# A change to a kernel

A Trainium2 kernel in raw Bass. Each change is traced through the code before it is run; then its result is given, and at the end why.

## The inputs

From the reference program:

~~~python
kernel_name = 'mk_xattn_seq_d1_seqx_r4_9a088f'
~~~

The reference program's inputs, by name, type and shape:

~~~text
x: float32 [2, 1024, 256]
ctx_768: float32 [2, 64, 192]
L0_xattn_ln1_g: float32 [256]
L0_xattn_ln1_b: float32 [256]
L0_xattn_ln2_g: float32 [256]
L0_xattn_ln2_b: float32 [256]
L0_xattn_ln3_g: float32 [256]
L0_xattn_ln3_b: float32 [256]
L0_xattn_sa_wq: float32 [256, 1024]
L0_xattn_sa_wk: float32 [256, 1024]
L0_xattn_sa_wv: float32 [256, 1024]
L0_xattn_sa_wo: float32 [1024, 256]
L0_xattn_sa_bo: float32 [256]
L0_xattn_ca_wq: float32 [256, 1024]
L0_xattn_ca_wk: float32 [192, 1024]
L0_xattn_ca_wv: float32 [192, 1024]
L0_xattn_ca_wo: float32 [1024, 256]
L0_xattn_ca_bo: float32 [256]
L0_xattn_ff_w1: float32 [256, 2048]
L0_xattn_ff_b1: float32 [2048]
L0_xattn_ff_w2: float32 [1024, 256]
L0_xattn_ff_b2: float32 [256]
~~~

## The kernel

This version passes the check below. Parts that the changes do not touch are left out, as marked.

~~~python
from contextlib import ExitStack
import concourse.bass as bass
from concourse import mybir
F32 = mybir.dt.float32
F32R = mybir.dt.float32r
ALU = mybir.AluOpType
ACT = mybir.ActivationFunctionType
AX = mybir.AxisListType.X
ds = bass.ds
P = 128
BANK = 512
EPS = 1e-5
def build_block(nc, x, cond, ln1_g, ln1_b, ln2_g, ln2_b, ln3_g, ln3_b, sa_wq, sa_wk, sa_wv, sa_wo, sa_bo,
                ca_wq, ca_wk, ca_wv, ca_wo, ca_bo, ff_w1, ff_b1, ff_w2, ff_b2, out):
    B, S, D = x.shape
    T, DC = cond.shape[1:]
    DA = sa_wq.shape[1]
    FF = ff_w2.shape[0]
    DH = 64
    NH = DA // DH
    NP = NH // 2
    NT = S // P
    KD = D // P
    NF = FF // P
    UP = 4
    NU = NP * UP
    UT = 4
    NPT = 4
    SCALE = float(DH) ** -0.5
    assert (B, S, D, T, DC, DA, FF) == (2, 1024, 256, 64, 192, 1024, 1024)
    with ExitStack() as ctx:
        def sb(name, shape, dt=F32):
            return ctx.enter_context(nc.sbuf_tensor(name, shape, dt))
        def sem(name):
            return ctx.enter_context(nc.semaphore(name))
        X = sb("X", [P, NT, D])
        hT = [sb("hT_hi", [P, KD, S], F32R), sb("hT_lo", [P, KD, S], F32R)]
        PR = sb("PR", [P, 2, UT, S])
        PT = [sb("PT_hi", [P, NPT, BANK], F32R), sb("PT_lo", [P, NPT, BANK], F32R)]
        QKT = sb("QKT", [P, 4, S], F32R)
        QKS = sb("QKS", [P, 6, S], F32R)
        VS = [sb(f"VS{h}", [P, NT, P], F32R) for h in range(2)]
        VX = sb("VX", [P, NT, P], F32R)
        WV_hi = sb("WV_hi", [P, KD, DA], F32R)
        OT = [sb("OT_hi", [P, BANK], F32R), sb("OT_lo", [P, BANK], F32R)]
# ... lines 46 to 51 left out
        ident = sb("ident", [P, P])
# ... lines 53 to 68 left out
        M_d = nc.dram_tensor("scratch_m", [2, B, P, KD, DA], F32, kind="Internal").ap()
        VW_d = nc.dram_tensor("scratch_vw", [2, B, P, NP, D], F32, kind="Internal").ap()
        V_d = nc.dram_tensor("scratch_v", [NH, P, NT, P], F32, kind="Internal").ap()
        SC = [ctx.enter_context(nc.psum_tensor(f"SC{i}", [P, 2 * BANK], F32)) for i in range(2)]
        TP = [ctx.enter_context(nc.psum_tensor(f"TP{i}", [P, BANK], F32)) for i in range(2)]
        PV = ctx.enter_context(nc.psum_tensor("PV", [P, BANK], F32))
        MISC = ctx.enter_context(nc.psum_tensor("MISC", [P, BANK], F32))
# ... lines 76 to 83 left out
        E = [PR[:, 1, i, :] for i in range(4)]
        G = [PR[:, 0, i, 0:BANK] for i in range(2)]
        U32 = [PR[:, 0, 2 + i, 0:BANK] for i in range(2)]
        WV = [WV_hi, QKS[:, 4:6, :]]
        vstage = [VS[0][:, :, :], VS[1][:, :, :], VX[:, :, :], QKS[:, 3, :].rearrange("p (k c) -> p k c", c=P)]
        NV = 2 * NT
# ... lines 90 to 92 left out
        m_x = sem("m_x"); m_out = sem("m_out"); m_cst = sem("m_cst"); m_cnd = sem("m_cnd")
        m_kv = sem("m_kv"); m_caq = sem("m_caq"); m_cao = sem("m_cao"); m_scr = [sem(f"m_scr{i}") for i in range(4)]
        m_w = sem("m_w"); m_wo = [sem("m_wo0"), sem("m_wo1")]; m_f = [sem("m_f0"), sem("m_f1")]
        m_qk = [sem("m_qk0"), sem("m_qk1")]; m_v = [sem("m_v0"), sem("m_v1")]
        m_m = sem("m_m"); m_vw = sem("m_vw")
        waited = sem("waited")
        p_id = sem("p_id"); p_blk = sem("p_blk")
        p_w = sem("p_w"); p_wo = [sem("p_wo0"), sem("p_wo1")]; p_f = sem("p_f"); p_wh = sem("p_wh")
# ... lines 101 to 104 left out
        s_sc = sem("s_sc"); d_max = sem("d_max"); a_exp = sem("a_exp"); d_rd = sem("d_rd")
        s_pt = sem("s_pt"); a_ph = sem("a_ph"); d_pl = sem("d_pl"); s_pv = sem("s_pv")
# ... lines 107 to 114 left out
        TERMS = [(0, 0), (0, 1), (1, 0)]
        PROJ = [("q", 0), ("k", 0), ("k", 1), ("q", 1)]
        NQ = len(PROJ)
        CHUNKS = 16
        def wait_apart(eng, signal, value):
            eng.wait_ge(signal, value)
            eng.sem_inc(waited, 1)
        block = ctx.enter_context(nc.Block())
        @block.sync
        def _(sp):
            def move(to, of, signal):
                sp.dma_start(to.bitcast(F32), of.bitcast(F32)).then_inc(signal, 16)
            def load_w(p):
                for m, w in enumerate((sa_wq, sa_wk)):
                    sp.dma_start(w_raw[:, m, :, :], w.rearrange("(k p) n -> p k n", p=P)[:, :, ds(p * P, P)])\
                      .then_inc(m_w, 16)
            def load_wo(h, p):
                for half in range(2):
                    sp.dma_start(wo_raw[h][64 * half:64 * half + 64, :], sa_wo[ds(p * P + 64 * h, 64), :])\
                      .then_inc(m_wo[h], 16)
            def place_qk(h):
                r = slice(64 * h, 64 * h + 64)
                for slot, (top, bottom) in enumerate(((0, 1), (2, 2), (3, 3))):
                    move(QKS[0:64, 3 * h + slot, :], QKT[r, top, :], m_qk[h])
                    move(QKS[64:128, 3 * h + slot, :], QKT[r, bottom, :], m_qk[h])
            def load_v(h, p):
                move(VS[h][:, :, :], V_d[ds(2 * p + h, 1)].rearrange("a p k c -> p (a k) c"), m_v[h])
            cw = lambda w: (w[0:P, :], w[P:DC, :])
# ... lines 143 to 169 left out
            with sp.Fori(0, B) as b:
                sp.wait_ge(s_pre, 25)
                sp.dma_start(X[:, :, :], x[ds(b, 1), :, :].rearrange("a (t p) d -> p (a t) d", p=P)).then_inc(m_x, 16)
                def moves(p, first, last):
                    g, U0 = b * NP + p, b * NU + p * UP
                    if not last:
                        wait_apart(sp, p_w, g + 2)
                        load_w_next(p)
                    if not first:
                        wait_apart(sp, s_pv, NT * U0)
                        load_v(1, p)
                    wait_apart(sp, p_wo[1], g + 1)
                    load_wo_next(1, p)
                    wait_apart(sp, p_wo[0], g + 1)
                    load_wo_next(0, p)
                    if last:
                        return
                    wait_apart(sp, d_qkv, NQ * (g + 1) + 4)
                    wait_apart(sp, s_sc, UT * (U0 + 2))
                    place_qk(0)
                    wait_apart(sp, s_sc, UT * (U0 + 4))
                    place_qk(1)
                    wait_apart(sp, s_pv, NT * (U0 + 2))
                    load_v(0, p + 1)
                def load_w_next(p):
                    nxt = p + 2
                    load_w(nxt if isinstance(nxt, int) and nxt < NP else (nxt % NP if isinstance(nxt, int) else nxt))
                def load_wo_next(h, p):
                    nxt = p + 1
                    load_wo(h, nxt % NP if isinstance(nxt, int) else nxt)
                wait_apart(sp, d_qkv, NQ * (b * NP) + NQ)
                place_qk(0)
                for i in range(NV):
                    wait_apart(sp, d_v, b * NV + i + 1)
                    move(V_d[8 * (i % 2):8 * (i % 2) + 8, :, i // 2, :].rearrange("h p c -> p h c"), vstage[i % 4], m_vst[i % 4])
                for i in range(4):
                    wait_apart(sp, m_vst[i], 16 * (NV // 4) * (b + 1))
                load_v(0, 0)
                load_v(1, 0)
                place_qk(1)
                wait_apart(sp, p_w, b * NP + 1)
                load_w(1)
                moves(0, True, False)
# ... lines 213 to 216 left out
                for i in range(NPT):
                    sp.wait_ge(m_scr[i], 64 * (16 // NPT))
                for h in range(2):
                    wait_apart(sp, m_qk[h], 96 * (b + 1) * NP)
                for l in range(2):
                    move(Mx[l], M_d[l, ds(b, 1)].rearrange("a p k n -> p (a k) n"), m_m)
                wait_apart(sp, s_sc, UT * NU * (b + 1))
                for l in range(2):
                    move(VWx[l], VW_d[l, ds(b, 1)].rearrange("a p n d -> p (a n) d"), m_vw)
# ... lines 226 to 231 left out
        def _(pool):
            def split(raw, hi, lo, count):
                nc.gpsimd.tensor_copy(hi, raw).then_inc(p_wh, 1)
                pool.wait_ge(p_wh, count)
                return nc.gpsimd.tensor_tensor(lo, raw, hi.bitcast(F32), ALU.subtract)
            nc.gpsimd.memset(ident[:, :], 0.0).then_inc(p_id, 1)
            pool.wait_ge(p_id, 1)
            nc.gpsimd.affine_select(out=ident[:, :], in_=ident[:, :], compare_op=ALU.not_equal, fill=1.0,
# ... lines 240 to 244 left out
            def load_chunk(c):
                stage = f_raw[:, c % 2, :]
                if c < 4:
                    dma = pool.dma_start(stage, sa_wv[P * (c // 2):P * (c // 2 + 1), BANK * (c % 2):BANK * (c % 2 + 1)])
                elif c < 12:
                    k, n = (c - 4) // 4, (c - 4) % 4
                    dma = pool.dma_start(stage, ff_w1[P * k:P * (k + 1), BANK * n:BANK * (n + 1)])
                else:
                    dma = pool.dma_start(stage.rearrange("p (f d) -> p f d", d=D),
                                         ff_w2[2 * P * (c - 12):2 * P * (c - 11), :].rearrange("(f p) d -> p f d", p=P))
                dma.then_inc(m_f[c % 2], 16)
            def chunk(l, c):
                if c < 4:
                    return WV[l][:, c // 2, BANK * (c % 2):BANK * (c % 2 + 1)]
                if c < 12:
                    return W1[l][:, (c - 4) // 4, BANK * ((c - 4) % 4):BANK * ((c - 4) % 4 + 1)]
                return W2[l][:, 2 * (c - 12):2 * (c - 11), :].rearrange("p f d -> p (f d)")
# ... lines 262 to 271 left out
            with pool.Fori(0, B) as b:
                def add_bias(i):
                    pool.wait_ge(d_z, NT * (3 * b + i + 1))
                    if i == 0:
                        pool.wait_ge(m_cst, 16 * 10)
                    nc.gpsimd.tensor_tensor(X[:, :, :], X[:, :, :],
                                            bias_row[:, i:i + 1, :].to_broadcast([P, NT, D]), ALU.add).then_inc(p_xb, 1)
                def split_wo(h, p, count):
                    g = b * NP + p
                    pool.wait_ge(m_wo[h], 32 * (g + 1))
                    if not (isinstance(p, int) and p == 0):
                        wait_apart(pool, s_op, 2 * UP * g - 4 * (1 - h))
                    else:
                        wait_apart(pool, d_z, NT * (3 * b + 1))
                    split(wo_raw[h][:, :], wo_s[h][0][:, :], wo_s[h][1][:, :], count).then_inc(p_wo[h], 1)
                def split_w(p, count):
                    g = b * NP + p
                    pool.wait_ge(m_w, 32 * (g + 1))
                    wait_apart(pool, s_qkv, NQ * g)
                    split(w_raw[:, :, :, :], w_s[0][:, :, :, :], w_s[1][:, :, :, :], count).then_inc(p_w, 1)
                per_b = 3 * NP + 4
# ... lines 293 to 303 left out
                pool.wait_ge(m_w, 32 * ((b + 1) * NP + 1))
                wait_apart(pool, s_qkv, NQ * (b + 1) * NP)
                split(w_raw[:, :, :, :], w_s[0][:, :, :, :], w_s[1][:, :, :, :], base + 3 * NP).then_inc(p_w, 1)
                add_bias(1)
                for t in range(NT):
                    C = b * NT + t
# ... lines 310 to 321 left out
        def _(pe):
# ... lines 323 to 359 left out
            def transpose_h(L):
                for n in range(4):
                    r, k = n // 2, n % 2
                    pe.wait_ge(d_z, NT * L + 4 * r + 4)
                    for i in range(4):
                        last = nc.tensor.transpose(SC[r][:, k * BANK + i * P:k * BANK + (i + 1) * P],
                                                   z[:, 4 * r + i, k * P:(k + 1) * P], ident[:, :])
                    last.then_inc(s_tr, 1)
            with pe.Fori(0, B) as b:
                def project(n, bank):
                    kind, half = PROJ[n]
                    m = "qk".index(kind)
                    for c, (l, r) in enumerate(TERMS):
                        for k in range(KD):
                            last = mm(bank[:, :], w_s[l][:, m, k, :], hT[r][:, k, half * BANK:(half + 1) * BANK],
                                      start=(c == 0 and k == 0), stop=(c == 2 and k == KD - 1))
                    last.then_inc(s_qkv, 1)
                def scores(tau):
                    h, qt = tau // 8 % 2, tau % 8
                    for half in range(2):
                        for l in range(2):
                            last = mm(SC[tau % 2][:, half * BANK:(half + 1) * BANK], QKS[:, 3 * h, qt * P:(qt + 1) * P],
                                      QKS[:, 3 * h + 1 + l, half * BANK:(half + 1) * BANK], start=(l == 0), stop=(l == 1))
                    last.then_inc(s_sc, 1)
                def attend(U, s, j):
                    h = s // 2
                    pe.wait_ge(d_pl, NT * U + j + 1)
                    for l in range(2):
                        last = mm(PV[:, :], VS[h][:, j, :], PT[l][:, j % NPT, :], start=(j == 0 and l == 0),
                                  stop=(j == NT - 1 and l == 1))
                    last.then_inc(s_pv, 1)
                def project_out(U, h, k):
                    for i in (2 * k, 2 * k + 1):
                        for c, (l, r) in enumerate(TERMS):
                            last = mm(MISC[:, D * (i % 2):D * (i % 2) + D], OT[l][:, i * P:(i + 1) * P],
                                      wo_s[h][r][:, :], start=(c == 0), stop=(c == 2))
                    last.then_inc(s_op, 1)
# ... lines 397 to 409 left out
                                      start=(c == 0 and k == 0), stop=(c == 2 and k == KD - 1))
                    last.then_inc(s_v, 1)
                pe.wait_ge(d_v, NV * (b + 1))
                pe.wait_ge(m_qk[0], 96 * (b * NP + 1))
                for tau in range(5):
                    if tau >= 2:
                        pe.wait_ge(a_exp, UT * NU * b + tau - 1)
                    scores(tau)
                def pair(p, first, last):
                    g, U0 = b * NP + p, b * NU + p * UP
                    for s in range(UP):
                        U = U0 + s
                        for j in range(NT):
                            if j == 0:
                                pe.wait_ge(a_exp, UT * U + UT)
                            if not (first and s == 0 and j < 2):
                                pe.wait_ge(d_pl, NT * U + j - 1)
                            for i in range(UT):
                                tr = nc.tensor.transpose(TP[j % 2][:, i * P:(i + 1) * P],
                                                         PR[:, s % 2, i, j * P:(j + 1) * P], ident[:, :])
                            tr.then_inc(s_pt, 1)
                            if j < 3 and not (first and s == 0):
                                attend(U - 1, (s - 1) % UP, j + 5)
                            if j == 4:
                                if s == 0:
                                    pe.wait_ge(m_v[0], 16 * (g + 1))
                                if s == 2:
                                    pe.wait_ge(m_v[1], 16 * (g + 1))
                                if not (first and s == 0):
                                    pe.wait_ge(d_ol, U)
                                attend(U, s, 0)
                            if j >= 4:
                                attend(U, s, j - 3)
                            tau = UT * s + 5 + j // 2
                            if j % 2 == 0 and not (last and tau >= 16):
                                pe.wait_ge(a_exp, UT * U0 + tau - 1)
                                if tau == 8:
                                    pe.wait_ge(m_qk[1], 96 * (g + 1))
                                if tau == 16:
                                    pe.wait_ge(m_qk[0], 96 * (g + 2))
                                scores(tau)
                            if j in (1, 3) and s < 2 and not last:
                                n = 2 * s + j // 2
                                if n == 0:
                                    pe.wait_ge(p_w, g + 2)
                                if j == 3 or (first and s < 2):
                                    pe.wait_ge(d_qkv, NQ * (g + 1) + n)
                                else:
                                    pe.wait_ge(d_x, 2 * U - 2)
                                project(n, MISC)
                            if j in (5, 7) and not (first and s == 0):
                                if j == 5:
                                    pe.wait_ge(d_ol, U)
                                    if s % 2 == 1:
                                        pe.wait_ge(p_wo[s // 2], g + 1)
                                    if s < 2 and not last:
                                        pe.wait_ge(d_qkv, NQ * (g + 1) + 2 * s + 2)
                                    elif not (first and s == 1):
                                        pe.wait_ge(d_x, 2 * U - 2)
                                else:
                                    pe.wait_ge(d_x, 2 * U - 1)
                                project_out(U - 1, (s - 1) % UP // 2, (j - 5) // 2)
                pair(0, True, False)
                with pe.Fori(1, NP - 1) as p:
                    pair(p, False, False)
                pair(NP - 1, False, True)
                UE = (b + 1) * NU
                for j in range(5, 8):
                    attend(UE - 1, 3, j)
                pe.wait_ge(d_ol, UE)
                for k in range(2):
                    pe.wait_ge(d_x, 2 * UE - 2 + k)
                    project_out(UE - 1, 1, k)
                transpose_h(3 * b + 1)
                pe.wait_ge(d_hl, 4 * (3 * b + 1) + 4)
                pe.wait_ge(m_m, 32 * (b + 1))
                for t in range(NT + 3):
                    C = b * NT + t
# ... lines 488 to 521 left out
                def ff_down(F, r, f):
                    pe.wait_ge(d_ul, F + 1)
                    for i in range(4):
                        bank = ((TP[0], TP[1]), (PV, MISC))[r][i // 2]
                        for c, (l, m) in enumerate(TERMS):
                            last = mm(bank[:, D * (i % 2):D * (i % 2) + D], PT[l][:, f % NPT, i * P:(i + 1) * P],
                                      W2[m][:, f, :], start=(f == 0 and c == 0 and i % 2 == 0),
                                      stop=(f == NF - 1 and c == 2), skip_group_check=True)
                    last.then_inc(s_w2, 1)
                for r in range(2):
                    for f in range(NF + 2):
                        F = b * 2 * NF + r * NF + f
# ... lines 534 to 546 left out
        def _(act):
            for i in range(16):
                bank = SC[i // 2 % 2][:, BANK * (i % 2):BANK * (i % 2 + 1)]
                act.wait_ge(s_pre, 10 + i)
                if i >= NPT:
                    act.wait_ge(m_scr[i % NPT], 64 * (i // NPT))
                nc.scalar.copy(PT[0][:, i % NPT, :], bank).then_inc(a_pre, 1)
            for i in range(NPT):
                act.wait_ge(m_scr[i], 64 * (16 // NPT))
            with act.Fori(0, B) as b:
                def norm(L):
                    act.wait_ge(d_mv, NT * (L + 1))
                    nc.scalar.activation(sd[:, :], mv[:, :, 1], ACT.Sqrt, bias=EPS).then_inc(a_sd, 1)
                    for n in range(4):
                        r, k = n // 2, n % 2
                        act.wait_ge(d_h, 4 * L + n + 1)
                        nc.scalar.copy(hT[0][:, k, r * BANK:(r + 1) * BANK], h32[:, k, r * BANK:(r + 1) * BANK]).then_inc(a_hh, 1)
                def split_qkv(g, n, bank):
                    kind, half = PROJ[n]
                    act.wait_ge(s_qkv, NQ * g + n + 1)
                    nc.scalar.mul(QKT[:, 2 * "qk".index(kind), half * BANK:(half + 1) * BANK], bank[:, :],
                                  SCALE if kind == "q" else 1.0).then_inc(a_qkv, 1)
                def exp(U0, tau):
                    u = tau // UT
                    act.wait_ge(d_max, UT * U0 + tau + 1)
                    nc.scalar.activation(PR[:, u % 2, tau % UT, :], SC[tau % 2][:, :], ACT.Exp,
                                         bias=nmax[:, tau % 4:tau % 4 + 1],
                                         accum_out=den[:, u % 2, tau % UT:tau % UT + 1]).then_inc(a_exp, 1)
                def split_out(U, first):
                    act.wait_ge(s_pv, NT * U + NT)
                    if not first:
                        act.wait_ge(s_op, 2 * U)
                    nc.scalar.copy(OT[0][:, :], PV[:, :]).then_inc(a_oh, 1)
                norm(3 * b)
                for n in range(NQ):
                    split_qkv(b * NP, n, (MISC, PV, TP[0], TP[1])[n])
                for i in range(NV):
                    act.wait_ge(s_v, b * NV + i + 1)
                    if i >= 4:
                        act.wait_ge(m_vst[i % 4], 16 * (b * (NV // 4) + i // 4))
                    nc.scalar.copy(vstage[i % 4][:, :, 0:DH],
                                   SC[i % 4 // 2][:, BANK * (i % 2):BANK * (i % 2 + 1)].rearrange("p (h d) -> p h d", d=DH))\
# ... lines 589 to 591 left out
                def pair(p, first, last):
                    g, U0 = b * NP + p, b * NU + p * UP
                    for s in range(UP):
                        U = U0 + s
                        for j in range(NT):
                            act.wait_ge(s_pt, NT * U + j + 1)
                            if not (first and s == 0 and j < NPT):
                                act.wait_ge(s_pv, NT * U + j - NPT + 1)
                            nc.scalar.copy(PT[0][:, j % NPT, :], TP[j % 2][:, :]).then_inc(a_ph, 1)
                            tau = UT * s + 5 + j // 2
                            if j % 2 == 1 and not (last and tau >= 16):
                                if j == 7:
                                    act.wait_ge(d_rd, U + 1)
                                exp(U0, tau)
                            if j == 3 and not (first and s == 0):
                                split_out(U - 1, first and s == 1)
                            if j in (2, 4) and s < 2 and not last:
                                n = 2 * s + j // 2 - 1
                                if n == 0:
                                    act.wait_ge(m_qk[1], 96 * (g + 1))
                                    act.wait_ge(m_qk[0], 96 * (g + 1))
                                split_qkv(g + 1, n, MISC)
                pair(0, True, False)
                with act.Fori(1, NP - 1) as p:
                    pair(p, False, False)
# ... lines 617 to 619 left out
                for t in range(NT + 2):
                    C = b * NT + t
                    if t < NT:
                        act.wait_ge(d_cs, C + 1)
                        nc.scalar.activation(E[t % 4], E[t % 4], ACT.Exp).then_inc(a_ce, 1)
                    if t >= 2:
                        for k in range(2):
                            act.wait_ge(s_ct, 2 * (C - 2) + k + 1)
                            if t >= 4:
                                act.wait_ge(s_co, C - 3)
                            nc.scalar.copy(PT[0][:, (2 * (t - 2) + k) % NPT, :], TP[k][:, :]).then_inc(a_ch, 1)
                norm(3 * b + 2)
                for r in range(2):
                    for f in range(NF + 1):
                        F = b * 2 * NF + r * NF + f
                        if f < NF:
                            act.wait_ge(s_ff, F + 1)
                            if r or f >= 2:
                                act.wait_ge(d_u, F - 1)
                            nc.scalar.activation(G[f % 2], SC[f % 2][:, 0:BANK], ACT.Gelu,
                                                 bias=b1[:, NF + f:NF + f + 1]).then_inc(a_g, 1)
                        if f >= 1:
                            act.wait_ge(d_u, F)
                            if r or f - 1 >= NPT:
                                act.wait_ge(s_w2, F - NPT)
                            nc.scalar.copy(PT[0][:, (f - 1) % NPT, :], U32[(f - 1) % 2]).then_inc(a_uh, 1)
        @block.vector
        def _(dve):
            V = nc.vector
            sub = ALU.subtract
            dve.wait_ge(s_pre, 1)
            V.tensor_copy(cndT[:, 0, :], MISC[:, 0:P])
            V.tensor_copy(cndT[0:DC - P, 1, :], MISC[0:DC - P, P:2 * P]).then_inc(d_pre, 1)
            dve.wait_ge(p_blk, 2)
            for m, blk in enumerate((kblk, vblk)):
# ... lines 655 to 662 left out
            for i in range(4):
                dve.wait_ge(s_pre, 6 + i)
                V.tensor_copy(wqT[:, 2 * i:2 * i + 2, :].rearrange("p n c -> p (n c)"),
                              (TP[0], TP[1], PV, MISC)[i][:, :]).then_inc(d_pre, 1)
            for i in range(16):
                bank = SC[i // 2 % 2][:, BANK * (i % 2):BANK * (i % 2 + 1)]
                dve.wait_ge(a_pre, i + 1)
                V.tensor_tensor(PT[1][:, i % NPT, :], bank, PT[0][:, i % NPT, :].bitcast(F32), sub).then_inc(d_pre, 1)
            with dve.Fori(0, B) as b:
                def norm(L, i):
# ... lines 673 to 680 left out
                    for t in range(NT):
                        V.tensor_scalar(z[:, t, :], X[:, t, :], mv[:, t, 0:1], rs[:, t:t + 1], sub, ALU.mult).then_inc(d_z, 1)
                    for n in range(5):
                        r, k = n // 2, n % 2
# ... lines 685 to 688 left out
                        if n >= 1:
                            r, k = (n - 1) // 2, (n - 1) % 2
                            dve.wait_ge(a_hh, 4 * L + n)
                            V.tensor_tensor(hT[1][:, k, r * BANK:(r + 1) * BANK], h32[:, k, r * BANK:(r + 1) * BANK],
                                            hT[0][:, k, r * BANK:(r + 1) * BANK].bitcast(F32), sub).then_inc(d_hl, 1)
                def split_qkv(g, n, bank):
                    kind, half = PROJ[n]
                    dve.wait_ge(a_qkv, NQ * g + n + 1)
                    m, cols = 2 * "qk".index(kind), slice(half * BANK, (half + 1) * BANK)
                    V.scalar_tensor_tensor(QKT[:, m + 1, cols], bank[:, :], SCALE if kind == "q" else 1.0,
                                           QKT[:, m, cols].bitcast(F32), ALU.mult, sub).then_inc(d_qkv, 1)
                def rowmax(U0, tau, fresh):
                    dve.wait_ge(s_sc, UT * U0 + tau + 1)
                    if not fresh:
                        dve.wait_ge(a_exp, UT * U0 + tau - 3)
                    V.tensor_reduce(nmax[:, tau % 4:tau % 4 + 1], SC[tau % 2][:, :], AX, ALU.max, negate=True).then_inc(d_max, 1)
                def split_out(U):
                    dve.wait_ge(a_oh, U + 1)
                    V.tensor_tensor(OT[1][:, :], PV[:, :], OT[0][:, :].bitcast(F32), sub).then_inc(d_ol, 1)
                def add_out(U, s, k):
                    dve.wait_ge(s_op, 2 * U + k + 1)
                    for i in (2 * k, 2 * k + 1):
                        t = UT * (s % 2) + i
                        last = V.scalar_tensor_tensor(X[:, t, :], MISC[:, D * (i % 2):D * (i % 2) + D],
                                                      rden[:, s % 2, i:i + 1], X[:, t, :], ALU.mult, ALU.add)
                    last.then_inc(d_x, 1)
                dve.wait_ge(m_x, 16 * (b + 1))
                dve.wait_ge(m_cst, 160)
# ... lines 717 to 719 left out
                for i in range(NV):
                    dve.wait_ge(a_v, b * NV + i + 1)
                    V.tensor_tensor(vstage[i % 4][:, :, DH:P],
                                    SC[i % 4 // 2][:, BANK * (i % 2):BANK * (i % 2 + 1)].rearrange("p (h d) -> p h d", d=DH),
                                    vstage[i % 4][:, :, 0:DH].bitcast(F32), sub).then_inc(d_v, 1)
                for tau in range(5):
                    rowmax(b * NU, tau, tau < 4)
                dve.wait_ge(p_xb, 3 * b + 1)
                def pair(p, first, last):
                    g, U0 = b * NP + p, b * NU + p * UP
                    for s in range(UP):
                        U = U0 + s
                        for j in range(NT):
                            dve.wait_ge(a_ph, NT * U + j + 1)
                            V.tensor_tensor(PT[1][:, j % NPT, :], TP[j % 2][:, :], PT[0][:, j % NPT, :].bitcast(F32),
                                            sub).then_inc(d_pl, 1)
                            tau = UT * s + 5 + j // 2
                            if j % 2 == 0 and not (last and tau >= 16):
                                rowmax(U0, tau, False)
                            if j == 1:
                                dve.wait_ge(a_exp, UT * U + UT)
                                if not (first and s < 2):
                                    dve.wait_ge(d_x, 2 * U - 2)
                                V.reciprocal(rden[:, s % 2, :], den[:, s % 2, :]).then_inc(d_rd, 1)
                            if j == 0 and not (first and s < 2):
                                add_out(U - 2, (s - 2) % UP, 1)
                            if j == 3 and not (first and s == 0):
                                split_out(U - 1)
                            if j in (2, 4) and s < 2 and not last:
                                split_qkv(g + 1, 2 * s + j // 2 - 1, MISC)
                            if j == 6 and not (first and s == 0):
                                add_out(U - 1, (s - 1) % UP, 0)
                pair(0, True, False)
                with dve.Fori(1, NP - 1) as p:
                    pair(p, False, False)
                pair(NP - 1, False, True)
                add_out((b + 1) * NU - 2, 2, 1)
                split_out((b + 1) * NU - 1)
                for k in range(2):
                    add_out((b + 1) * NU - 1, 3, k)
                dve.wait_ge(d_x, 2 * NU * (b + 1))
                norm(3 * b + 1, 1)
                dve.wait_ge(p_xb, 3 * b + 2)
                for t in range(NT + 3):
                    C = b * NT + t
                    if t < NT:
                        ps3 = SC[t % 2][:, :].rearrange("p (h k) -> p h k", k=T)
                        bc = lambda v: v[:, t % 2, :].rearrange("p (h a) -> p h a", a=1).to_broadcast([P, NH, T])
                        dve.wait_ge(s_cs, C + 1)
                        V.tensor_reduce(cmax[:, t % 2, :], ps3, AX, ALU.max).then_inc(d_cm, 1)
                        dve.wait_ge(d_cm, C + 1)
                        if t >= 4:
                            dve.wait_ge(s_ct, 2 * (C - 3))
                        V.tensor_tensor(E[t % 4].rearrange("p (h k) -> p h k", k=T), ps3, bc(cmax), sub).then_inc(d_cs, 1)
                    if 1 <= t < NT + 1:
                        dve.wait_ge(a_ce, C)
# ... lines 776 to 781 left out
                    if 2 <= t < NT + 2:
                        for k in range(2):
                            dve.wait_ge(a_ch, 2 * (C - 2) + k + 1)
                            slot = (2 * (t - 2) + k) % NPT
                            V.tensor_tensor(PT[1][:, slot, :], TP[k][:, :], PT[0][:, slot, :].bitcast(F32), sub).then_inc(d_cl, 1)
                    if t >= 3:
                        dve.wait_ge(s_co, C - 2)
                        V.tensor_tensor(X[:, t - 3, :], (PV, MISC)[(t - 3) % 2][:, 0:D], X[:, t - 3, :], ALU.add).then_inc(d_cx, 1)
                dve.wait_ge(d_cx, NT * (b + 1))
                norm(3 * b + 2, 2)
                dve.wait_ge(p_xb, 3 * b + 3)
                for r in range(2):
                    for f in range(NF + 1):
                        F = b * 2 * NF + r * NF + f
# ... lines 796 to 801 left out
                        if f >= 1:
                            dve.wait_ge(a_uh, F)
                            V.tensor_tensor(PT[1][:, (f - 1) % NPT, :], U32[(f - 1) % 2],
                                            PT[0][:, (f - 1) % NPT, :].bitcast(F32), sub).then_inc(d_ul, 1)
                    dve.wait_ge(s_w2, NF * (2 * b + r + 1))
                    for i in range(2):
                        xs = X[:, 4 * r + 2 * i:4 * r + 2 * i + 2, :].rearrange("p t d -> p (t d)")
                        V.tensor_tensor(xs, ((TP[0], TP[1]), (PV, MISC))[r][i][:, :], xs, ALU.add).then_inc(d_fx, 1)
_INS = ['x', 'ctx_768'] + ['L0_xattn_' + n for n in (
    'ln1_g', 'ln1_b', 'ln2_g', 'ln2_b', 'ln3_g', 'ln3_b', 'sa_wq', 'sa_wk', 'sa_wv', 'sa_wo', 'sa_bo',
    'ca_wq', 'ca_wk', 'ca_wv', 'ca_wo', 'ca_bo', 'ff_w1', 'ff_b1', 'ff_w2', 'ff_b2')]
_OUTS = [((2, 1024, 256), 'float32')]
def kernel(**inputs):
# ... lines 815 to 820 left out
    for name in _INS:
        a = _np.ascontiguousarray(inputs[name])
        arrays[f"in_{name}_dram"] = a
        args.append(nc.dram_tensor(f"in_{name}_dram", a.shape, _mybir.dt.from_np(a.dtype), kind="ExternalInput").ap())
    for i, (shape, dtype) in enumerate(_OUTS):
        dt = _mybir.dt.from_np(_np.dtype(dtype))
        args.append(nc.dram_tensor(f"out_{i}_dram", shape, dt, kind="ExternalOutput").ap())
# ... lines 828 to 832 left out
~~~

## The check

Each version is built for the chip and then run in the instruction-level simulator with its race detector on. The run must end, and the outputs must be finite and agree with the reference within bounds. A version can fail by a data race, a semaphore race, a deadlock, NaN or inf, wrong values, a read of memory that it has not written, or a refusal by the build. The simulator fills memory that was never written with NaN and refuses most reads of bytes that still belong to an earlier tile.

## Change 1, to the kernel above

~~~diff
--- before.py
+++ after.py
@@ -93,7 +93,7 @@
         m_x = sem("m_x"); m_out = sem("m_out"); m_cst = sem("m_cst"); m_cnd = sem("m_cnd")
         m_kv = sem("m_kv"); m_caq = sem("m_caq"); m_cao = sem("m_cao"); m_scr = [sem(f"m_scr{i}") for i in range(4)]
         m_w = sem("m_w"); m_wo = [sem("m_wo0"), sem("m_wo1")]; m_f = [sem("m_f0"), sem("m_f1")]
-        m_qk = [sem("m_qk0"), sem("m_qk1")]; m_v = [sem("m_v0"), sem("m_v1")]
+        m_qk = [sem("m_qk0"), sem("m_qk1")]; m_q1 = [sem("m_q10"), sem("m_q11")]; m_v = [sem("m_v0"), sem("m_v1")]
         m_m = sem("m_m"); m_vw = sem("m_vw")
         waited = sem("waited")
         p_id = sem("p_id"); p_blk = sem("p_blk")
@@ -132,11 +132,14 @@
                 for half in range(2):
                     sp.dma_start(wo_raw[h][64 * half:64 * half + 64, :], sa_wo[ds(p * P + 64 * h, 64), :])\
                       .then_inc(m_wo[h], 16)
-            def place_qk(h):
+            def place_q(h, half, signal):
+                r, cols = slice(64 * h, 64 * h + 64), slice(half * BANK, (half + 1) * BANK)
+                move(QKS[0:64, 3 * h, cols], QKT[r, 0, cols], signal)
+                move(QKS[64:128, 3 * h, cols], QKT[r, 1, cols], signal)
+            def place_k(h):
                 r = slice(64 * h, 64 * h + 64)
-                for slot, (top, bottom) in enumerate(((0, 1), (2, 2), (3, 3))):
-                    move(QKS[0:64, 3 * h + slot, :], QKT[r, top, :], m_qk[h])
-                    move(QKS[64:128, 3 * h + slot, :], QKT[r, bottom, :], m_qk[h])
+                move(QKS[0:64, 3 * h + 1:3 * h + 3, :], QKT[r, 2:4, :], m_qk[h])
+                move(QKS[64:128, 3 * h + 1:3 * h + 3, :], QKT[r, 2:4, :], m_qk[h])
             def load_v(h, p):
                 move(VS[h][:, :, :], V_d[ds(2 * p + h, 1)].rearrange("a p k c -> p (a k) c"), m_v[h])
             cw = lambda w: (w[0:P, :], w[P:DC, :])
@@ -184,11 +187,16 @@
                     load_wo_next(0, p)
                     if last:
                         return
+                    wait_apart(sp, d_qkv, NQ * (g + 1) + 3)
+                    wait_apart(sp, s_sc, UT * (U0 + 2))
+                    place_k(0)
+                    place_q(0, 0, m_qk[0])
                     wait_apart(sp, d_qkv, NQ * (g + 1) + 4)
-                    wait_apart(sp, s_sc, UT * (U0 + 2))
-                    place_qk(0)
+                    place_q(0, 1, m_q1[0])
                     wait_apart(sp, s_sc, UT * (U0 + 4))
-                    place_qk(1)
+                    place_k(1)
+                    place_q(1, 0, m_qk[1])
+                    place_q(1, 1, m_q1[1])
                     wait_apart(sp, s_pv, NT * (U0 + 2))
                     load_v(0, p + 1)
                 def load_w_next(p):
@@ -198,7 +206,9 @@
                     nxt = p + 1
                     load_wo(h, nxt % NP if isinstance(nxt, int) else nxt)
                 wait_apart(sp, d_qkv, NQ * (b * NP) + NQ)
-                place_qk(0)
+                place_k(0)
+                place_q(0, 0, m_qk[0])
+                place_q(0, 1, m_q1[0])
                 for i in range(NV):
                     wait_apart(sp, d_v, b * NV + i + 1)
                     move(V_d[8 * (i % 2):8 * (i % 2) + 8, :, i // 2, :].rearrange("h p c -> p h c"), vstage[i % 4], m_vst[i % 4])
@@ -206,7 +216,9 @@
                     wait_apart(sp, m_vst[i], 16 * (NV // 4) * (b + 1))
                 load_v(0, 0)
                 load_v(1, 0)
-                place_qk(1)
+                place_k(1)
+                place_q(1, 0, m_qk[1])
+                place_q(1, 1, m_q1[1])
                 wait_apart(sp, p_w, b * NP + 1)
                 load_w(1)
                 moves(0, True, False)
@@ -217,7 +229,8 @@
                 for i in range(NPT):
                     sp.wait_ge(m_scr[i], 64 * (16 // NPT))
                 for h in range(2):
-                    wait_apart(sp, m_qk[h], 96 * (b + 1) * NP)
+                    wait_apart(sp, m_qk[h], 64 * (b + 1) * NP)
+                    wait_apart(sp, m_q1[h], 32 * (b + 1) * NP)
                 for l in range(2):
                     move(Mx[l], M_d[l, ds(b, 1)].rearrange("a p k n -> p (a k) n"), m_m)
                 wait_apart(sp, s_sc, UT * NU * (b + 1))
@@ -410,8 +423,10 @@
                                       start=(c == 0 and k == 0), stop=(c == 2 and k == KD - 1))
                     last.then_inc(s_v, 1)
                 pe.wait_ge(d_v, NV * (b + 1))
-                pe.wait_ge(m_qk[0], 96 * (b * NP + 1))
-                for tau in range(5):
+                pe.wait_ge(m_qk[0], 64 * (b * NP + 1))
+                for tau in range(6):
+                    if tau == 4:
+                        pe.wait_ge(m_q1[0], 32 * (b * NP + 1))
                     if tau >= 2:
                         pe.wait_ge(a_exp, UT * NU * b + tau - 1)
                     scores(tau)
@@ -419,62 +434,61 @@
                     g, U0 = b * NP + p, b * NU + p * UP
                     for s in range(UP):
                         U = U0 + s
-                        for j in range(NT):
-                            if j == 0:
+                        for jj in range(NT // 2):
+                            if jj == 0:
                                 pe.wait_ge(a_exp, UT * U + UT)
-                            if not (first and s == 0 and j < 2):
-                                pe.wait_ge(d_pl, NT * U + j - 1)
-                            for i in range(UT):
-                                tr = nc.tensor.transpose(TP[j % 2][:, i * P:(i + 1) * P],
-                                                         PR[:, s % 2, i, j * P:(j + 1) * P], ident[:, :])
-                            tr.then_inc(s_pt, 1)
-                            if j < 3 and not (first and s == 0):
-                                attend(U - 1, (s - 1) % UP, j + 5)
-                            if j == 4:
-                                if s == 0:
-                                    pe.wait_ge(m_v[0], 16 * (g + 1))
-                                if s == 2:
-                                    pe.wait_ge(m_v[1], 16 * (g + 1))
+                            for j in (2 * jj, 2 * jj + 1):
+                                if not (first and s == 0 and j < 2):
+                                    pe.wait_ge(d_pl, NT * U + j - 1)
+                                for i in range(UT):
+                                    tr = nc.tensor.transpose(TP[j % 2][:, i * P:(i + 1) * P],
+                                                             PR[:, s % 2, i, j * P:(j + 1) * P], ident[:, :])
+                                tr.then_inc(s_pt, 1)
+                            if jj == 0 and not (first and s == 0):
+                                attend(U - 1, (s - 1) % UP, NT - 2)
+                                attend(U - 1, (s - 1) % UP, NT - 1)
+                            if jj == 1:
+                                if s % 2 == 0:
+                                    pe.wait_ge(m_v[s // 2], 16 * (g + 1))
                                 if not (first and s == 0):
                                     pe.wait_ge(d_ol, U)
-                                attend(U, s, 0)
-                            if j >= 4:
-                                attend(U, s, j - 3)
-                            tau = UT * s + 5 + j // 2
-                            if j % 2 == 0 and not (last and tau >= 16):
+                            if jj >= 1:
+                                attend(U, s, 2 * jj - 2)
+                                attend(U, s, 2 * jj - 1)
+                            tau = UT * s + 6 + jj
+                            if not (last and tau >= 16):
                                 pe.wait_ge(a_exp, UT * U0 + tau - 1)
-                                if tau == 8:
-                                    pe.wait_ge(m_qk[1], 96 * (g + 1))
-                                if tau == 16:
-                                    pe.wait_ge(m_qk[0], 96 * (g + 2))
+                                if tau in (8, 16):
+                                    pe.wait_ge(m_qk[tau // 8 % 2], 64 * (g + tau // 8))
+                                if tau in (12, 20) or first and tau == 6:
+                                    pe.wait_ge(m_q1[tau // 8 % 2], 32 * (g + max(tau // 8, 1)))
                                 scores(tau)
-                            if j in (1, 3) and s < 2 and not last:
-                                n = 2 * s + j // 2
+                            if jj in (0, 3) and s < 2 and not last:
+                                n = 2 * s + jj // 3
                                 if n == 0:
                                     pe.wait_ge(p_w, g + 2)
-                                if j == 3 or (first and s < 2):
+                                if n in (0, 1, 3) and not (first and s == 0):
+                                    pe.wait_ge(d_x, 2 * U - 2 * (n == 0))
+                                elif n > 0:
                                     pe.wait_ge(d_qkv, NQ * (g + 1) + n)
-                                else:
-                                    pe.wait_ge(d_x, 2 * U - 2)
                                 project(n, MISC)
-                            if j in (5, 7) and not (first and s == 0):
-                                if j == 5:
-                                    pe.wait_ge(d_ol, U)
+                            if jj in (1, 2) and not (first and s == 0):
+                                if jj == 1:
                                     if s % 2 == 1:
                                         pe.wait_ge(p_wo[s // 2], g + 1)
-                                    if s < 2 and not last:
-                                        pe.wait_ge(d_qkv, NQ * (g + 1) + 2 * s + 2)
-                                    elif not (first and s == 1):
+                                    if s < 3 and not last:
+                                        pe.wait_ge(d_qkv, NQ * (g + 1) + (1, 3, 4)[s])
+                                    else:
                                         pe.wait_ge(d_x, 2 * U - 2)
                                 else:
                                     pe.wait_ge(d_x, 2 * U - 1)
-                                project_out(U - 1, (s - 1) % UP // 2, (j - 5) // 2)
+                                project_out(U - 1, (s - 1) % UP // 2, jj - 1)
                 pair(0, True, False)
                 with pe.Fori(1, NP - 1) as p:
                     pair(p, False, False)
                 pair(NP - 1, False, True)
                 UE = (b + 1) * NU
-                for j in range(5, 8):
+                for j in (NT - 2, NT - 1):
                     attend(UE - 1, 3, j)
                 pe.wait_ge(d_ol, UE)
                 for k in range(2):
@@ -593,24 +607,26 @@
                     g, U0 = b * NP + p, b * NU + p * UP
                     for s in range(UP):
                         U = U0 + s
-                        for j in range(NT):
-                            act.wait_ge(s_pt, NT * U + j + 1)
-                            if not (first and s == 0 and j < NPT):
-                                act.wait_ge(s_pv, NT * U + j - NPT + 1)
-                            nc.scalar.copy(PT[0][:, j % NPT, :], TP[j % 2][:, :]).then_inc(a_ph, 1)
-                            tau = UT * s + 5 + j // 2
-                            if j % 2 == 1 and not (last and tau >= 16):
-                                if j == 7:
+                        for jj in range(NT // 2):
+                            if not last and ((s < 2 and jj == 1) or (1 <= s < 3 and jj == 0)):
+                                n = 2 * s - 1 + jj
+                                if n == 0:
+                                    for h in range(2):
+                                        act.wait_ge(m_qk[h], 64 * (g + 1))
+                                        act.wait_ge(m_q1[h], 32 * (g + 1))
+                                split_qkv(g + 1, n, MISC)
+                            for j in (2 * jj, 2 * jj + 1):
+                                act.wait_ge(s_pt, NT * U + j + 1)
+                                if not (first and s == 0 and j < NPT):
+                                    act.wait_ge(s_pv, NT * U + j - NPT + 1)
+                                nc.scalar.copy(PT[0][:, j % NPT, :], TP[j % 2][:, :]).then_inc(a_ph, 1)
+                            if jj == 0 and not (first and s == 0):
+                                split_out(U - 1, first and s == 1)
+                            tau = UT * s + 5 + jj
+                            if not (last and tau >= 16):
+                                if jj == 3:
                                     act.wait_ge(d_rd, U + 1)
                                 exp(U0, tau)
-                            if j == 3 and not (first and s == 0):
-                                split_out(U - 1, first and s == 1)
-                            if j in (2, 4) and s < 2 and not last:
-                                n = 2 * s + j // 2 - 1
-                                if n == 0:
-                                    act.wait_ge(m_qk[1], 96 * (g + 1))
-                                    act.wait_ge(m_qk[0], 96 * (g + 1))
-                                split_qkv(g + 1, n, MISC)
                 pair(0, True, False)
                 with act.Fori(1, NP - 1) as p:
                     pair(p, False, False)
@@ -722,38 +738,36 @@
                     V.tensor_tensor(vstage[i % 4][:, :, DH:P],
                                     SC[i % 4 // 2][:, BANK * (i % 2):BANK * (i % 2 + 1)].rearrange("p (h d) -> p h d", d=DH),
                                     vstage[i % 4][:, :, 0:DH].bitcast(F32), sub).then_inc(d_v, 1)
-                for tau in range(5):
+                for tau in range(6):
                     rowmax(b * NU, tau, tau < 4)
                 dve.wait_ge(p_xb, 3 * b + 1)
                 def pair(p, first, last):
                     g, U0 = b * NP + p, b * NU + p * UP
                     for s in range(UP):
                         U = U0 + s
-                        for j in range(NT):
-                            dve.wait_ge(a_ph, NT * U + j + 1)
-                            V.tensor_tensor(PT[1][:, j % NPT, :], TP[j % 2][:, :], PT[0][:, j % NPT, :].bitcast(F32),
-                                            sub).then_inc(d_pl, 1)
-                            tau = UT * s + 5 + j // 2
-                            if j % 2 == 0 and not (last and tau >= 16):
-                                rowmax(U0, tau, False)
-                            if j == 1:
+                        for jj in range(NT // 2):
+                            if not last and ((s < 2 and jj == 1) or (1 <= s < 3 and jj == 0)):
+                                split_qkv(g + 1, 2 * s - 1 + jj, MISC)
+                            if jj >= 2 and not (first and s == 0):
+                                add_out(U - 1, (s - 1) % UP, jj - 2)
+                            for j in (2 * jj, 2 * jj + 1):
+                                dve.wait_ge(a_ph, NT * U + j + 1)
+                                V.tensor_tensor(PT[1][:, j % NPT, :], TP[j % 2][:, :], PT[0][:, j % NPT, :].bitcast(F32),
+                                                sub).then_inc(d_pl, 1)
+                            if jj == 0:
+                                if not (first and s == 0):
+                                    split_out(U - 1)
                                 dve.wait_ge(a_exp, UT * U + UT)
                                 if not (first and s < 2):
                                     dve.wait_ge(d_x, 2 * U - 2)
                                 V.reciprocal(rden[:, s % 2, :], den[:, s % 2, :]).then_inc(d_rd, 1)
-                            if j == 0 and not (first and s < 2):
-                                add_out(U - 2, (s - 2) % UP, 1)
-                            if j == 3 and not (first and s == 0):
-                                split_out(U - 1)
-                            if j in (2, 4) and s < 2 and not last:
-                                split_qkv(g + 1, 2 * s + j // 2 - 1, MISC)
-                            if j == 6 and not (first and s == 0):
-                                add_out(U - 1, (s - 1) % UP, 0)
+                            tau = UT * s + 6 + jj
+                            if not (last and tau >= 16):
+                                rowmax(U0, tau, False)
                 pair(0, True, False)
                 with dve.Fori(1, NP - 1) as p:
                     pair(p, False, False)
                 pair(NP - 1, False, True)
-                add_out((b + 1) * NU - 2, 2, 1)
                 split_out((b + 1) * NU - 1)
                 for k in range(2):
                     add_out((b + 1) * NU - 1, 3, k)
~~~

### Trace

1. The diff, in order:
 - `m_q1[0..1]` are new semaphores.
 - `place_qk` becomes `place_k` (QKS slots 3h+1, 3h+2) and `place_q` (slot 3h, by half).
 - SP `moves` gates head 0 at d_qkv +3, and at +4 for the second q half. The prelude and closing waits are recounted.
 - PE prelude scores 6 taus. The PE pair runs in `jj` steps of two transposes, with attends, scores, projections and out-projections moved.
 - ACT pair: `split_qkv`, `split_out` and `exp` are moved.
 - DVE prelude has 6 rowmaxes. In the pair, `add_out`, `split_out`, `reciprocal` and `rowmax` move, and one tail `add_out` goes.

2. DMA counts. `place_k(h)` issues two DMAs on m_qk[h] and `place_q(h,0)` two more: 4·16 = 64. `place_q(h,1)` gives 32 on m_q1[h]. Each b has one prelude placement plus NP-1 in `moves`, so the closing 64·(b+1)·NP and 32·(b+1)·NP are exact. Every wait is for a full group, as the Trainium skill's DMA page demands (only the full count means landed).

3. Placement content. The old slot map was (0,1),(2,2),(3,3). The new slots 3h+1:3h+3 take QKT 2:4 in both partition halves, and slot 3h takes rows 0 and 1. Shapes [64,2,1024] and [64,512] match on both sides, and partitions are dim 0. The bytes are the same.

4. Are the sources ready at d_qkv +3? PROJ is q0,k0,k1,q1. Three splits give both k halves and q half 0; q half 1 waits for +4. Closed by those two waits. Destinations: slots 0-2 wait s_sc 4(U0+2), so taus 0..7 are finished. Slots 3-5 wait s_sc 4(U0+4), taus 0..15.

5. PE consumption. tau = 4s+6+jj runs 6..21; tau 22 is the next pair's 6; the prelude covers 0..5. Prelude tau 4 waits m_q1[0]. Tau 8 waits m_qk[1] at 64(g+1), tau 12 m_q1[1] at 32(g+1), tau 16 m_qk[0] at 64(g+2), tau 20 m_q1[0] at 32(g+2). q tiles 4..7 are the second half and begin exactly at 4, 12, 20. The last pair stops at 15.

6. Can a later increment meet those waits? The next m_qk[0] and m_q1[0] group needs d_qkv of the following pair, behind a PE projection issued after the wait. The next m_qk[1] and m_q1[1] group needs s_sc through tau 15, past taus 8 and 12. ACT also waits for all four semaphores at n=0 before overwriting QKT, and DVE follows through a_qkv. No semaphore race there.

7. Scores and softmax. PE waits a_exp ≥ tau-1, so exp(tau-2) has left that SC tensor. DVE rowmax runs 6..21 after prelude 0..5; nmax slot tau%4 waits for exp(tau-4). ACT runs exp 5..20. Its prelude exp lines are partly left out, but the pair's first tau stays 5, so that count is unchanged. Exp 8 at s=0, jj=3 overwrites PR half 0 after s_pt for j=7 and after d_rd U+1. Den and PR close.

8. Is there a cycle at the first trip? PE jj=0: transposes 0,1, then scores(6) needs exp 4, from the prelude. DVE jj=0 then does rowmax(6). ACT jj=0 does exp(5) from rowmax(5), in the prelude. PE jj=1 scores(7) needs exp(5). ACT jj=1 exp(6) needs rowmax(6). At jj=3, scores(9) needs exp(7) of ACT jj=2. All point backward. In a middle unit, scores(10) at s=1 needs exp 8 of the preceding jj=3. No cycle.

9. PT and TP. Hi copy j waits s_pv ≥ 8U+j-3. For j=0 that needs attends 0..4 of U-1, and j=1 needs 0..5, issued by its jj=3. For j=2,3 it needs attends 6 and 7, at PE jj=0 of U. For j=4,5 it needs attends 0,1 from PE jj=1. j=6,7 need 2,3 from jj=2. Each TP bank is refilled only after d_pl of j-2. Closed on both reuse and progress.

10. PV and OT. PE jj=0 ends unit U-1; ACT `split_out(U-1)` waits s_pv 8U, DVE waits a_oh, and PE waits d_ol U at jj=1 before attend 0. That wait also covers OT reads at jj=1,2. ACT reuses OT after s_op 2(U-1), issued in the previous unit's jj=1,2. V tiles are awaited at jj=1 of s=0 and s=2; the old head-1 tile's last reader is before SP's s_pv 8·U0 gate.

11. MISC, the most heavily rearranged bank. Middle pair:
 - s=0 jj0: project n=0 waits d_x 2U-2, which DVE reached in the previous unit.
 - Both splits run at jj1; project_out k=0 waits d_qkv +1.
 - k=1 at jj2 waits d_x 2U-1, from DVE jj2 add_out.
 - n=1 at jj3 waits d_x 2U, from DVE jj3 add_out, which stands before its lo splits.
 - s=1: n=2 waits d_qkv +2, given at the head of DVE jj0. project_out waits +3. n=3 waits d_x 2U.
 - s=2: project_out waits +4, from DVE jj0.
 - s=3: d_x 2U-2.
 No reader and writer overlap, and no wait depends on a later instruction.

12. First pair: n=0 loses its old d_qkv wait. Does the prelude split of MISC still read it? PE has already waited `d_v, NV*(b+1)`, given by DVE after its prelude QKV splits; the skill states VectorE's queue is strict FIFO, and these V splits follow the QKV ones. Those DVE prelude lines are left out, but the d_qkv SP wait and V order place them first. n=1 waits d_qkv +1, n=2 +2, s=1 project_out +3, n=3 d_x 2U. Closed.

13. X and rden. Unit U-1's add_outs run at jj2,3 of U, while reciprocal(U) writes the other parity. Reciprocal waits d_x 2U-2, so U-2's use of that rden and U-3's X tile are finished. The removed tail add_out for UE-2 now happens at s=3, jj3; the tail keeps only UE-1. d_x totals 2·NU per b.

14. Pool. Its order is partly left out. p_w g+2 is still awaited after every project_out through U0-2 and before those of U0-1, exactly the former relation, so s_op thresholds 8g-4 and 8g remain reachable. s=1 waits p_wo[0], s=3 p_wo[1], while s=0 uses the earlier head-1 weights, guarded by s_op 8g.

15. Forecast: the riskiest new access is projection n=1 or n=3 into MISC at jj=3 against DVE's `add_out` read, closed by `pe.wait_ge(d_x, 2 * U - 2 * (n == 0))`. The next is the early head-0 placement, closed by the +3 and +4 gates. No fault was found, so a pass is expected.

Verdict before the run: it passes the check (chance of passing: 88 in 100).

### Result

The version passed the check.

## Why change 1 passed

A near version deadlocked:

~~~text
DeadlockException: Deadlock detected!
simulate(): machine quiescent with 19 timeline(s) still parked — deadlock:
  Core 0: DVE waits for ACT, ACT waits for PE, PE waits for DVE.
  The program has branches, so an instruction said to be still to come may never run.
  Core 0: DVE is stuck at I-6074 (TensorScalarPtr, kernel.py:714): a_qkv (Sem159) is 8 and must be >= 9. ACT I-4116 (Activation, kernel.py:581) adds 1 on each pass of its loop, and ACT is stuck in that loop at I-4602; 11 more instructions would add to it.
  Core 0: ACT is 
~~~

From that version to this one:

~~~diff
--- before.py
+++ after.py
@@ -469,5 +469,5 @@
                                     pe.wait_ge(p_w, g + 2)
                                 if n in (0, 1, 3) and not (first and s == 0):
-                                    pe.wait_ge(d_x, 2 * U)
+                                    pe.wait_ge(d_x, 2 * U - 2 * (n == 0))
                                 elif n > 0:
                                     pe.wait_ge(d_qkv, NQ * (g + 1) + n)
~~~

The easiest place to break is the projection n = 0 into MISC, at s = 0, jj = 0. The accumulator may be overwritten only after the last `add_out` read. It must also not wait for an `add_out` that depends on later PE work.

Here `pe.wait_ge(d_x, 2 * U - 2 * (n == 0))` asks for 2U-2, meaning all units through U-2. DVE reached that in the previous unit's jj = 2 and 3. For n = 1 and n = 3, at jj = 3, the line asks for 2U. PE has already issued both `project_out` calls of U-1, at jj = 1 and 2, so 2U is reachable.

The near version asked for 2U at n = 0 too. At b = 0, pair 1, U = 4, that is 8 while d_x is 6. The missing two come from `add_out(U - 1, ...)`, whose `project_out` stands after the blocked wait on PE.

The projection is never issued, so ACT's `split_qkv` lacks s_qkv 9 and DVE lacks a_qkv 9. The message prints exactly "a_qkv (Sem159) is 8 and must be >= 9" and the ring DVE, ACT, PE. 8 is the prelude's 4 plus pair 0's 4. PE's own wait is cut off in the message; d_x is likely, as the only line that differs.

The deciding rule comes from the code: a wait may count only increments whose producers do not need later instructions of the waiting engine.

The trace in hindsight. The forecast was right. Step 11 decided it: it places n = 0 at "d_x 2U-2, which DVE reached in the previous unit" and n = 1 and n = 3 at 2U after both out-projections. Step 15 quotes the very line, though for n = 1 and n = 3.



Step 12 names left-out DVE prelude lines, but the printed chain closes it: SP waits d_qkv before `place_k(0)`, and PE waits m_qk[0]. Steps 7 and 14 rest partly on left-out lines (ACT's prelude exps, Pool's order). The simulator run ended without deadlock or race there; it settles nothing about the chip.

To carry over. When work sharing one PSUM bank is reordered across engines, check each wait threshold at each call site. It must cover the bank's last reader, yet count no increment that needs an instruction standing later on the waiting engine.
